# A change to a kernel

A Trainium2 kernel in raw Bass. Each change is traced through the code before it is run; then its result is given, and at the end why.

## The inputs

From the reference program:

~~~python
kernel_name = 'mk_seq_preln_d1_jaxref_r8_72e79f'
~~~

The reference program's inputs, by name, type and shape:

~~~text
L0_attn_x: float32 [2, 1024, 128]
L0_attn_W_attn: float32 [128, 384]
L0_attn_b_attn: float32 [384]
L0_attn_W_proj: float32 [128, 128]
L0_attn_b_proj: float32 [128]
L0_ffn_Wg: float32 [8, 128]
L0_ffn_W1: float32 [8, 512, 128]
L0_ffn_b1: float32 [8, 512]
L0_ffn_Wo: float32 [128, 256]
L0_ffn_bo: float32 [128]
~~~

## The kernel

This version passes the check below. Parts that the changes do not touch are left out, as marked.

~~~python
import concourse.bass as bass
from concourse import mybir
from contextlib import ExitStack
F32 = mybir.dt.float32
F32R = mybir.dt.float32r
U32 = mybir.dt.uint32
ALU = mybir.AluOpType
ACT = mybir.ActivationFunctionType
AX = mybir.AxisListType
P = 128
B, T, C = 2, 1024, 128
H, DH = 16, 8
WIN, POOLED, LEVELS = 64, 8, 4
NB = T // WIN
GH = 4
NG = H // GH
UNITS = B * NG
LK = LEVELS * POOLED
GK = GH * (LK - POOLED)
TT = T // P
SLOTS = 3
HR = GH * DH
VC = HR + GH
SR = SLOTS * HR
E, HID = 8, 256
TOPK = 2
LN_EPS, GATE_EPS = 1e-5, 1e-9
QSCALE = 1.0 / float(DH) ** 0.5
PAD = WIN
C_IDENT = 0
C_BAND = C_IDENT + P
C_POOLM = C_BAND + WIN
POOLC = sum(P // (POOLED << l) for l in range(LEVELS))
C_VMASK = C_POOLM + POOLC
C_DEN = C_VMASK + HR
C_IOTA = C_DEN + GH
C_HEAD = C_IOTA + E
C_BARRED = C_HEAD + GH
C_COLS = C_BARRED + WIN
def shape_constants(np):
# ... lines 41 to 45 left out
    weight = POOLED * 2.0 ** ((np.arange(P) % LK) // POOLED)
    at = C_POOLM
# ... lines 48 to 52 left out
    for j in range(GH):
        c[j * LK:(j + 1) * LK, C_VMASK + j * DH:C_VMASK + (j + 1) * DH] = weight[:LK, None]
        c[j * LK:(j + 1) * LK, C_DEN + j] = weight[:LK]
# ... lines 56 to 60 left out
    def paired(w, bias):
        rows = np.array(w, np.float32)
        rows[C - 1] = bias
        last = np.array(np.broadcast_to(w[C - 1], w.shape), np.float32)
        last[C - 1] = 0.0
        return rows, last
    def by_row(w):
        w = np.array(w, np.float32)
        for t in range(2):
            part = w[..., t * C:(t + 1) * C]
            part[...] = part.reshape(part.shape[:-1] + (NG, GH, DH)).swapaxes(-1, -3).reshape(part.shape).copy()
        return w
# ... lines 73 to 81 left out
GENERAL = {"xT", "pl", "qd", "kd", "k0", "qk", "kp", "v", "pv", "guard", "shiftT", "shiftR", "proj", "x2T", "gatelog", "hidT", "y"}
ACT_LAST = {"v", "hidT", "shiftR"}
ACT_FIRST = {"xT", "qk", "kp", "x2T", "qd", "kd", "k0"}
APART = {"k0"}
LAG = 3
GUARD_AT = [4, 3, 2, 2, 2, 2, 2]
DIRECT = [0, 1, 2, 4]
HEADS_BY_DVE = [("heads", u, j) for u in DIRECT for j in (2, 3)]
SPU = 2 + NB // 2
def schedule():
# ... lines 92 to 95 left out
    unmasked, local, norms = [], [], []
    def mask():
        s.append(("mask",) + unmasked.pop(0))
    def attend():
        u, k = local.pop(0)
        s.append(("out", u, k))
        if k % 4 == 1:
            s.extend(norms)
            norms.clear()
        if k % 4 == 3:
            norms.append(("values", u, k // 4))
        if k == NB // 2 - 1:
            norms.append(("norm", u))
# ... lines 109 to 121 left out
    for i, (u, at) in enumerate([(4, 6), (4, 8), (5, 6), (5, 8), (6, 5), (6, 7), (7, 0), (7, 1)]):
# ... lines 123 to 165 left out
SCHEDULE = schedule()
GEN = [s for s in SCHEDULE if s[0] in GENERAL]
GEN_AT = {s: n for n, s in enumerate(GEN)}
GEN_FIRST = [5, 6, 7, 0, 1, 2, 4, 5, 6, 7, 2, 1, 6, 7]
GEN_BANK = GEN_FIRST + [5 + n % 3 for n in range(len(GEN) - len(GEN_FIRST))]
GEN_PREV = [max([m for m in range(n) if GEN_BANK[m] == GEN_BANK[n]], default=None) for n in range(len(GEN))]
GEN_LAST = {b: max(n for n in range(len(GEN_FIRST)) if GEN_FIRST[n] == b) for b in (0, 1, 2, 4)}
SCORE_BANKS = 3
HID_BANKS = 5
P_RING = 5
SIG_RING, TMP_RING = 3, 5
LAST_BY_PE = 2
LAST_EXPERTS = [(B * TT - 1, e) for e in range(E - LAST_BY_PE, E)]
STAGES = 2
BARRED_BY_PE = (2, 5)
IDLE = {("xT", 0, 0): 22, ("guard", 0, 0): 4, ("score", 0, 0): 2}
IDLE_POOLING = 4
LN_TILES = TT // 2
def build(nc, x_d, wqkv_d, wproj_d, bproj_d, wg_d, w1_d, wo_d, bo_d, const_d, out_d):
    ctx = ExitStack()
    with ctx:
        def sb(name, shape, dt=F32):
            return ctx.enter_context(nc.sbuf_tensor(name, shape, dt))
        def sem(name):
            return ctx.enter_context(nc.semaphore(name))
        const = sb("const", [P, C_COLS])
# ... lines 192 to 195 left out
        attT = sb("attT", [P, T])
        denom = sb("denom", [P, T])
# ... lines 198 to 204 left out
        dcomp = sb("dcomp", [P, P])
        stage = denom[WIN:WIN + VC, :]
        q_dram = [nc.dram_tensor(f"q_rows{b}", (SLOTS * P, T), F32).ap() for b in range(B)]
        k_dram = [nc.dram_tensor(f"k_rows{b}", (2 * P, T), F32).ap() for b in range(B)]
        r_dram = [nc.dram_tensor(f"r_rows{b}", (H, T), F32).ap() for b in range(B)]
        p_dram = [nc.dram_tensor(f"p_rows{b}", (SLOTS * P, NB * LK), F32).ap() for b in range(B)]
# ... lines 211 to 220 left out
        vwin = sb("vwin", [P, NB, C])
        vpool = [sb(f"vpool{b}", [P, NB, NG, VC]) for b in range(B)]
        rden = vpool[0][:, :, :, :].rearrange("p c g d -> p (c g d)")[:, 0:T]
# ... lines 224 to 229 left out
        vaug = [sb(f"vaug{i}", [P, NB // 2, GH, VC]) for i in range(2)]
        work = sb("work", [P, P_RING * 512 + 2 * NB * WIN])
        prob = [work[:, i * 512:(i + 1) * 512].rearrange("p (c j q) -> p c j q", c=2, j=GH) for i in range(P_RING)]
        probp = [work[:, P_RING * 512 + i * T:P_RING * 512 + (i + 1) * T].rearrange("p (c q) -> p c q", q=WIN) for i in range(2)]
# ... lines 234 to 268 left out
        zeros = sb("zeros", [P, 1])
        yout = [sb(f"yout{i}", [P, C]) for i in range(2)]
        bank = [ctx.enter_context(nc.psum_tensor(f"bank{i}", [P, 512], F32)) for i in range(8)]
        def gen_bank(step):
            return bank[GEN_BANK[GEN_AT[step]]]
        x_in = [sem(f"x_in{b}") for b in range(3)]
# ... lines 275 to 279 left out
        den_in, rden_ready, rden_in = sem("den_in"), sem("rden_ready"), sem("rden_in")
        zeros_ready, queries_blank, keys_blank, blank_act = sem("zeros_ready"), sem("queries_blank"), sem("keys_blank"), sem("blank_act")
# ... lines 282 to 288 left out
        gen_dve = sem("gen_dve")
        gen_act = sem("gen_act")
# ... lines 291 to 302 left out
        value_in = sem("value_in")
        score_full, exp_done, out_done, norm_done, vaug_ready = (sem(n) for n in ("score_full", "exp_done", "out_done", "norm_done", "vaug_ready"))
# ... lines 305 to 311 left out
        def wait_gen_done(eng, step):
            before = GEN[:GEN_AT[step] + 1]
            if step[0] in APART:
                eng.wait_ge(k0_done, sum(s[0] in APART for s in before))
            elif step[0] in ACT_LAST:
                eng.wait_ge(gen_act, sum(s[0] in ACT_LAST for s in before))
            else:
                eng.wait_ge(gen_dve, sum(s[0] not in ACT_LAST and s[0] not in APART for s in before))
        def barred_by_pe(lo):
            return lo % (NB // 2) in BARRED_BY_PE
        def wait_prob(eng, lo):
            if barred_by_pe(lo):
                eng.wait_ge(exp_done, lo // (NB // 2) * SPU + 2 + lo % (NB // 2) + 1)
            else:
                eng.wait_ge(mask_done, sum(not barred_by_pe(k) for k in range(lo + 1)))
        def wait_gen_full(eng, step):
            eng.wait_ge(gen_full, GEN_AT[step] + 1)
        def wait_gen_hi(eng, step):
            eng.wait_ge(gen_hi, sum(s[0] in ACT_FIRST for s in GEN[:GEN_AT[step] + 1]))
        def wait_unit_loads(eng, u, *sems):
            for pair, counts in sems:
                eng.wait_ge(pair[u % 2], 16 * sum(counts[u % 2:u + 1:2]))
        def head_columns(eng, u, j):
            wait_gen_done(eng, ("kd", u))
            if u >= 2:
                eng.wait_ge(score_full, (u - 2) * SPU + 2)
            out = pkm[u % 2][0:SR, :, j, :]
            src = pks[:, :].bitcast(F32).rearrange("p (c k) -> p c k", k=LK)
            mine = const[0:SR, C_HEAD + j:C_HEAD + j + 1]
            if ("heads", u, j) in HEADS_BY_DVE:
                eng.tensor_scalar(out, src, mine, None, ALU.mult).then_inc(pkm_ready, 1)
            else:
                eng.activation(out, src, ACT.Copy, scale=mine).then_inc(pkm_ready, 1)
        QST, KST, QMK = (qst_in, [0, 3, 3, 3, 3, 1, 1, 1]), (kst_in, [0, 3, 3, 3, 2, 2, 2, 2]), (qmk_in, [GH] * UNITS)
        SHIFT, SHIFT_HEADS = (shift_in, [0] + [1] * (UNITS - 1)), (shift_heads_in, [1] * UNITS)
        PKM = (pkm_in, [0 if u in DIRECT else GH for u in range(UNITS)])
        block = ctx.enter_context(nc.Block())
        @block.sync
        def _(sp):
# ... lines 351 to 360 left out
            def move(dst, src):
                return sp.dma_start(dst.bitcast(F32), src.bitcast(F32))
            def load_w1(n):
                if n >= STAGES:
                    sp.wait_ge(w1_ready, n - STAGES + 1)
                sp.dma_start(w1_stage[n % STAGES][:, :, :], w1_d[:, n]).then_inc(w1_in[n % STAGES], 16)
            def spill(dst, src, loaded):
                move(dst, src).then_inc(loaded, 16)
            def spill_queries(b):
                wait_gen_done(sp, ("qk", b, 0, 1))
                spill(q_dram[b][0:P, :], q_hi, q_spilled[b])
                spill(q_dram[b][P:SLOTS * P, :].rearrange("(n p) t -> p n t", n=2), arena[:, 0:2, :], q_spilled[b])
            def spill_keys(b):
                wait_gen_done(sp, ("qk", b, 1, 1))
                spill(k_dram[b].rearrange("(n p) t -> p n t", n=2), arena[:, 2:4, :], k_spilled[b])
            def spill_pooled(b):
                wait_gen_done(sp, ("kp", b))
                spill(p_dram[b][2 * P:SLOTS * P, :], kpool_hi, p_spilled[b])
                spill(p_dram[b][0:2 * P, :].rearrange("(n p) t -> p n t", n=2), kpool[:, :, :], p_spilled[b])
# ... lines 380 to 392 left out
            def load_pooled(u):
                b, g, s = u // NG, u % NG, u % 2
                sp.wait_ge(p_spilled[b], 32)
                sp.wait_ge(score_full, (u - 2) * SPU + 2)
                for j in range(GH):
                    sp.dma_start(pkm[s][j:SR:GH, :, j, :].bitcast(F32),
                                 p_dram[b][GH * j + g:SLOTS * P:GH * NG, :].rearrange("r (c k) -> r c k", k=LK)).then_inc(pkm_in[s], 16)
            def load_keys(u):
                b, g, s = u // NG, u % NG, u % 2
                if u >= 2:
                    sp.wait_ge(score_full, (u - 1) * SPU)
                if u < NG:
                    wait_gen_done(sp, ("qk", 0, 1, 1))
                    for n, src in enumerate((k_hi, k_lo, k_hi)):
                        move(kst[s][n * HR:(n + 1) * HR, PAD:], src[g:P:NG, :]).then_inc(kst_in[s], 16)
                    return
                sp.wait_ge(k_spilled[b], 16)
                sp.dma_start(kst[s][0:2 * HR, PAD:].bitcast(F32), k_dram[b][g:2 * P:NG, :]).then_inc(kst_in[s], 16)
                sp.dma_start(kst[s][2 * HR:SR, PAD:].bitcast(F32), k_dram[b][g:P:NG, :]).then_inc(kst_in[s], 16)
            def load_head_queries(u):
                b, g, s = u // NG, u % NG, u % 2
# ... lines 414 to 416 left out
                elif u <= NG:
                    wait_unit_loads(sp, u, QST)
                    if u == 1:
                        sp.wait_ge(blank_act, 3)
# ... lines 421 to 425 left out
            def gather_outputs(u):
                g = u % NG
                rows = slice(g * HR, (g + 1) * HR)
                sp.wait_ge(norm_done, u + 1)
                if u == NG:
                    wait_gen_full(sp, ("proj", 0, 1))
                    sp.wait_ge(rden_in, 16)
                sp.dma_start(dcomp[rows, :], stage[HR:VC, :]).then_inc(den_in, 16)
                sp.dma_start(attT[rows, :], stage[0:HR, :]).then_inc(value_in, 16)
            def load_reciprocals(b):
                sp.wait_ge(rden_ready, b + 1)
                if b:
                    sp.wait_ge(spread_done, 2)
                else:
                    sp.wait_ge(out_done, 8 * NG)
                sp.dma_start(r_dram[b], dcomp[:, :]).then_inc(r_spilled, 16)
                sp.wait_ge(r_spilled, 16 * (b + 1))
                sp.dma_start(rden, r_dram[b].unsqueeze(1).broadcast_to([H, DH, T])).then_inc(rden_in, 16)
            load_head_queries(0)
            load_queries(1)
# ... lines 446 to 482 left out
        def _(gp):
            steps = [0]
            def then(ins):
                steps[0] += 1
                ins.then_inc(pool_step, 1)
                gp.wait_ge(pool_step, steps[0])
            then(gp.memset(nhalf[:, :], -0.5))
            def rstd_of(n):
                cols = slice(LN_TILES * (n % 2), LN_TILES * (n % 2 + 1))
                gp.wait_ge(veps_ready, n + 1)
                gp.tensor_tensor(rstd[:, cols], veps[:, cols], nhalf[:, cols], ALU.pow).then_inc(rstd_ready, 1)
                if n >= 2 * B:
                    gp.wait_ge(rstd_ready, n + 1)
                    then(gp.tensor_tensor(nmr[:, cols], mv[:, cols, 0], rstd[:, cols], ALU.mult))
                    gp.tensor_scalar(nmr[:, cols], nmr[:, cols], -1.0, None, ALU.mult).then_inc(nmr_ready, 1)
            def add_bproj(b):
                gp.wait_ge(xn_ready, 2 * (b + 1))
                gp.wait_ge(late_in, 80)
                gp.tensor_tensor(xres[:, b * TT:(b + 1) * TT, :], xres[:, b * TT:(b + 1) * TT, :],
                                 bproj_b[:, :].unsqueeze(1).broadcast_to([P, TT, C]), ALU.add).then_inc(xb_ready, 1)
            def values_of(hu):
                u, h = hu // 2, hu % 2
                b, g = u // NG, u % NG
                if hu >= 2:
                    gp.wait_ge(out_done, 4 * (hu - 1))
                half = NB // 2
                for j in range(GH):
                    c0 = (g * GH + j) * DH
                    ins = gp.tensor_copy(vaug[hu % 2][:, :, j, j * DH:(j + 1) * DH], vwin[:, h * half:(h + 1) * half, c0:c0 + DH])
                ins.then_inc(vaug_ready, 1)
            def blank_queries(i):
                gp.memset(qmk[i][:, :, :].bitcast(F32), 0.0).then_inc(queries_blank, 1)
            def low_wqkv():
                gp.wait_ge(wqkv_high, 2)
                gp.wait_ge(xn_ready, 2)
                gp.tensor_tensor(w3_lo[:, :, :, :], w3, w3_hi[:, :, :, :].bitcast(F32), ALU.subtract).then_inc(wqkv_ready, 1)
                gp.tensor_tensor(wqkv_lo[:, :], wqkv[:, 0, :], wqkv_hi[:, :].bitcast(F32), ALU.subtract).then_inc(wqkv_ready, 1)
            def constants():
                gp.wait_ge(const_in, 16)
                gp.tensor_copy(ident_r[:, :], ident)
                gp.tensor_copy(bar, const[:, C_BARRED:C_BARRED + WIN]).then_inc(bar_ready, 1)
                for b in range(B):
                    ins = gp.tensor_copy(vpool[b][:, :, :, HR:VC].rearrange("p c g d -> p (c g) d"),
                                         const[:, C_DEN:C_DEN + GH].unsqueeze(1).broadcast_to([P, NB * NG, GH]))
                then(ins)
                for i in range(2):
                    gp.tensor_copy(pkm[i][SR:SR + 2 * GH, :, :, :],
                                   const[SR:SR + 2 * GH, C_HEAD:C_HEAD + GH].unsqueeze(1).unsqueeze(3).broadcast_to([2 * GH, NB, GH, LK])).then_inc(heads_ready, 1)
                    gp.wait_ge(heads_ready, i + 1)
            def half_windows(b, n):
                wait_gen_done(gp, ("v", b, n))
                k = 4 if n == 0 else 3
                if n == 0 and b:
                    gp.wait_ge(vaug_ready, UNITS)
                    gp.wait_ge(xb_ready, 1)
                    gp.wait_ge(rstd_ready, 2 * B)
                elif b == 0 and n:
                    gp.wait_ge(vaug_ready, 1)
                then(gp.tensor_copy(vwin[WIN:P, 8 * n:8 * n + 7:2, :], vwin[0:WIN, 8 * n + 1:8 * n + 8:2, :]))
                then(gp.tensor_copy(vwin[0:WIN, 8 * n + 2:8 * n + 2 * k + 1:2, :], vwin[WIN:P, 8 * n + 1:8 * n + 2 * k:2, :]))
            def whole_wqkv():
                gp.wait_ge(wqkv_in, 16)
                gp.tensor_tensor(wqkv[:, 0, :], wqkv[:, 0, :], wqkv[:, 1, :], ALU.subtract).then_inc(wqkv_whole, 1)
# ... lines 546 to 552 left out
            for i in range(2):
                gp.wait_ge(blank_act, 1 + i)
                for j in range(GH):
                    ins = gp.memset(vaug[i][:, :, j, HR + j:HR + j + 1], 1.0)
            then(ins)
            then(gp.memset(vwin[0:WIN, 0, :], 0.0))
            n_ln = 2
            def whole_w1(n):
                st = w1_stage[n % STAGES]
                gp.wait_ge(w1_in[n % STAGES], 16 * (n // STAGES + 1))
                gp.tensor_tensor(st[:, 0, :], st[:, 0, :], st[:, 1, :], ALU.subtract).then_inc(w1_whole, 1)
            adds = 0
            for step in SCHEDULE:
                if step[0] == "values":
                    hu = 2 * step[1] + step[2]
                    if hu + 2 < 2 * UNITS:
                        values_of(hu + 2)
                elif step[0] == "stat2" or (step[0] == "stat" and step[1] == 1):
# ... lines 571 to 576 left out
                elif step[0] == "v":
                    _, b, n = step
                    half_windows(b, n)
                    if b == 0:
                        values_of(n)
# ... lines 582 to 591 left out
        def _(act):
            act.dma_start(wqkv, wqkv_d).then_inc(wqkv_in, 16)
            act.wait_ge(zeros_ready, 1)
            def blank_values(i):
                act.activation(vaug[i][:, :, :, :].rearrange("p c j d -> p (c j d)"), zeros[:, 0:1].broadcast_to([P, NB // 2 * GH * VC]),
                               ACT.Copy).then_inc(blank_act, 1)
            for i in range(2):
                blank_values(i)
            act.wait_ge(wqkv_whole, 1)
            act.activation(wqkv_hi[:, :], wqkv[:, 0, :], ACT.Copy).then_inc(wqkv_high, 1)
            act.activation(w3_hi[:, :, :, :], w3, ACT.Copy).then_inc(wqkv_high, 1)
            act.activation(wk3[:, :, :, :], wqkv[:, 0, C:2 * C].rearrange("p (r g) -> p g r", g=NG)[:, 0:NG - 1, :].unsqueeze(2)
                           .broadcast_to([P, NG - 1, SLOTS, HR]), ACT.Copy).then_inc(wqkv_high, 1)
            act.activation(qmk[1][:, :, :], zeros[:, 0:1].unsqueeze(2).broadcast_to([P, GH, T]), ACT.Copy).then_inc(blank_act, 1)
            sc = lo = hn = 0
            for step in SCHEDULE:
# ... lines 608 to 638 left out
                elif kind == "shift load":
# ... lines 640 to 646 left out
                    else:
                        wait_gen_done(act, ("shiftT", u))
                        if u == 1:
                            act.wait_ge(blank_act, 3)
# ... lines 651 to 654 left out
                elif kind == "kp":
                    b = step[1]
                    wait_gen_full(act, step)
                    if b:
                        act.wait_ge(p_spilled[0], 32)
                    act.activation(kpool_hi, gen_bank(step)[:, :], ACT.Copy).then_inc(gen_hi, 1)
                elif kind == "v":
                    _, b, n = step
                    wait_gen_full(act, step)
                    if b:
                        act.wait_ge(vaug_ready, UNITS)
                    full = gen_bank(step)[:, :].rearrange("p (w c) -> p w c", w=4)
                    act.activation(vwin[:, 8 * n + 1:8 * n + 8:2, :], full, ACT.Copy).then_inc(gen_act, 1)
                elif kind == "w1":
# ... lines 669 to 672 left out
                    elif n == 4:
                        act.wait_ge(pkm_ready, GH * len(DIRECT))
                    act.activation(w1T_hi[n], w1_stage[n % STAGES][:, 0, :], ACT.Copy).then_inc(w1_high, 1)
                elif kind == "x2T":
                    _, b, n = step
# ... lines 678 to 689 left out
                elif kind == "score":
                    _, u, i = step
                    act.wait_ge(score_full, sc + 1)
                    if i < 2:
                        if u >= 2:
                            act.wait_ge(out_done, 8 * (u - 1))
                        act.activation(probp[u % 2][:, 8 * i:8 * (i + 1), :],
                                       bank[sc % SCORE_BANKS][:, :].rearrange("p (c q) -> p c q", q=WIN), ACT.Exp).then_inc(exp_done, 1)
                    else:
                        if lo >= P_RING:
                            act.wait_ge(out_done, lo - P_RING + 1)
                        act.activation(prob[lo % P_RING][:, :, :, :],
                                       bank[sc % SCORE_BANKS][:, :].rearrange("p (c j q) -> p c j q", c=2, j=GH), ACT.Exp).then_inc(exp_done, 1)
                        lo += 1
                    sc += 1
                elif kind == "norm":
                    u = step[1]
                    ob = bank[3 + u % 2]
                    act.wait_ge(out_done, 8 * (u + 1))
                    if u:
                        act.wait_ge(den_in, 16 * u)
                        act.wait_ge(value_in, 16 * u)
                    for e in range(2):
                        ins = act.activation(stage[:, :].rearrange("p (k e q) -> p k e q", e=2, q=WIN)[:, :, e, :],
                                             ob[64 * e:64 * e + VC, :].rearrange("p (k q) -> p k q", q=WIN), ACT.Copy)
                    ins.then_inc(norm_done, 1)
# ... lines 716 to 718 left out
                elif kind == "hidden":
                    act.wait_ge(hid_full, hn + 1)
                    if hn == 0:
                        act.wait_ge(out_done, 8 * UNITS)
                    if hn >= SIG_RING:
                        act.wait_ge(hid_done, hn - SIG_RING + 1)
                    act.activation(sig[hn % SIG_RING][:, :], bank[hn % HID_BANKS][:, HID:2 * HID], ACT.Sigmoid).then_inc(sig_done, 1)
                    hn += 1
                elif kind == "hidT":
# ... lines 728 to 734 left out
        def _(dve):
            steps = [0]
            def then(ins):
                steps[0] += 1
                ins.then_inc(dve_step, 1)
                dve.wait_ge(dve_step, steps[0])
# ... lines 741 to 755 left out
            def normalise(tiles):
                o = LN_TILES * (lns[1] % 2)
                lns[1] += 1
                dve.wait_ge(rstd_ready, lns[1])
                for i, t in enumerate(tiles):
                    ins = dve.tensor_scalar(xnorm[:, t, 0:C - 1], xres[:, t, 0:C - 1], mv[:, o + i, 0:1], rstd[:, o + i:o + i + 1], ALU.subtract, ALU.mult)
                return ins
            def tiles_of(b, n):
                return range(b * TT + 4 * n, b * TT + 4 * n + 4)
# ... lines 765 to 805 left out
            for step in SCHEDULE:
# ... lines 807 to 847 left out
                elif kind == "qk":
                    _, b, t, n = step
                    cols = slice(512 * n, 512 * (n + 1))
                    dve.scalar_tensor_tensor(arena[:, 2 * t + 1, cols], bk[:, :], (QSCALE, 1.0)[t],
                                             arena[:, 2 * t, cols].bitcast(F32), ALU.mult, ALU.subtract).then_inc(gen_dve, 1)
                elif kind == "kp":
                    dve.tensor_tensor(kpool_lo, bk[:, :], kpool_hi.bitcast(F32), ALU.subtract).then_inc(gen_dve, 1)
                elif kind == "pv":
                    _, b, m = step
                    dve.tensor_tensor(vpool[b][:, 4 * m:4 * m + 4, :, 0:HR].rearrange("p c g (j d) -> p (c g) j d", j=GH),
                                      bk[:, 0:4 * HR].rearrange("p (n d) -> p n d", d=DH).unsqueeze(2).broadcast_to([P, 4 * NG, GH, DH]),
                                      const[:, C_VMASK:C_VMASK + HR].rearrange("p (j d) -> p j d", j=GH).unsqueeze(1)
                                      .broadcast_to([P, 4 * NG, GH, DH]), ALU.mult).then_inc(gen_dve, 1)
                elif kind == "guard":
                    _, u, m = step
                    if u and m == 0:
                        dve.wait_ge(shift_ready, u)
                        wait_gen_full(dve, ("shiftT", u - 1) if u > 1 else ("shiftR", 1))
                    dve.tensor_reduce(nshift[:, :, :].rearrange("p j i -> p i j")[:, 4 * m:4 * m + 4, :],
                                      bk[:, 0:4 * GK].rearrange("p (i j k) -> p i j k", i=4, j=GH), AX.X, ALU.max, negate=True).then_inc(gen_dve, 1)
                elif kind == "shift":
                    u = step[1]
# ... lines 870 to 880 left out
                elif kind == "mask":
                    _, u, k = step
                    if not barred_by_pe(lo):
                        dve.wait_ge(exp_done, u * SPU + 2 + k + 1)
                        tile = prob[lo % P_RING][:, :, :, :].rearrange("p c j q -> p (c j) q")
                        dve.tensor_tensor(tile, tile, band.unsqueeze(1).broadcast_to([P, 2 * GH, WIN]), ALU.min).then_inc(mask_done, 1)
                    lo += 1
                elif kind == "rden":
                    dve.wait_ge(den_in, 16 * NG * (step[1] + 1))
                    dve.reciprocal(dcomp[:, :], dcomp[:, :]).then_inc(rden_ready, 1)
                elif kind == "spread":
                    _, b, h = step
                    cols = slice(512 * h, 512 * (h + 1))
                    dve.wait_ge(value_in, 16 * NG * (b + 1))
                    dve.wait_ge(rden_in, 16 * (b + 1))
                    dve.tensor_tensor(attT[:, cols], attT[:, cols], rden[:, cols], ALU.mult).then_inc(spread_done, 1)
                elif kind == "proj":
                    _, b, n = step
                    tiles = slice(b * TT + 4 * n, b * TT + 4 * n + 4)
                    dve.wait_ge(xb_ready, b + 1)
                    dve.tensor_tensor(xres[:, tiles, :], xres[:, tiles, :], bk[:, :].rearrange("p (t c) -> p t c", t=4), ALU.add)\
                       .then_inc(gen_dve, 1)
                elif kind == "stat2":
                    _, b, n = step
# ... lines 905 to 952 left out
        def _(pe):
            def split3(out, lhs, rhs, start=True, stop=True):
                pe.matmul(out, lhs[0], rhs[0], start=start, stop=False)
                pe.matmul(out, lhs[0], rhs[1], start=False, stop=False)
                return pe.matmul(out, lhs[1], rhs[0], start=False, stop=stop)
# ... lines 958 to 960 left out
            for step in SCHEDULE:
# ... lines 962 to 1085 left out
                elif kind == "score":
# ... lines 1087 to 1104 left out
                    else:
# ... lines 1106 to 1117 left out
                        for k in range(2):
                            c = 2 * (i - 2) + k
                            ins = pe.matmul(out[:, k * 256:(k + 1) * 256], kst[s][0:SR + 2, c * WIN:c * WIN + P],
                                            qmk[s][0:SR + 2, :, c * WIN:(c + 1) * WIN], start=not barred, stop=(k == 1 or not barred))
                    ins.then_inc(score_full, 1)
                    sc += 1
                elif kind == "out":
                    _, u, k = step
                    hu = 2 * u + k // 4
                    ob = bank[3 + u % 2]
                    wait_prob(pe, lo)
                    if k % 4 == 0:
                        pe.wait_ge(vaug_ready, hu + 1)
                    if k == 0 and u >= 2:
                        pe.wait_ge(norm_done, u - 1)
                    if k == 0 and u == 1:
                        wait_gen_done(pe, GEN[GEN_LAST[4]])
                    if k % 2 == 0 and u % NG == 0:
                        wait_gen_done(pe, ("pv", u // NG, k // 2))
                    o = [ob[64 * e:64 * e + VC, k * WIN:(k + 1) * WIN] for e in range(2)]
                    for j in range(GH):
                        for e in range(2):
                            pe.matmul(o[e], vaug[hu % 2][:, (2 * k + e) % 8, j, :], prob[lo % P_RING][:, e, j, :], start=(j == 0), stop=False)
                    for e in range(2):
                        c = 2 * k + e
                        ins = pe.matmul(o[e], vpool[u // NG][:, c, u % NG, :], probp[u % 2][:, c, :], start=False, stop=True)
                    ins.then_inc(out_done, 1)
                    lo += 1
                elif kind == "hidden":
# ... lines 1147 to 1150 left out
                    elif hn == 0:
                        pe.wait_ge(exp_done, UNITS * SPU)
                    elif hn == SCORE_BANKS:
                        pe.wait_ge(norm_done, UNITS)
# ... lines 1155 to 1164 left out
def kernel(**inputs):
# ... lines 1166 to 1170 left out
    for name, a in weights_by_input(np, inputs).items():
        arrays[name] = np.ascontiguousarray(a)
        args.append(nc.dram_tensor(name, arrays[name].shape, mybir.dt.from_np(arrays[name].dtype), kind="ExternalInput").ap())
    args.append(nc.dram_tensor("out", (B, T, C), F32, kind="ExternalOutput").ap())
# ... lines 1175 to 1178 left out
~~~

## The check

Each version is built for the chip and then run in the instruction-level simulator with its race detector on. The run must end, and the outputs must be finite and agree with the reference within bounds. A version can fail by a data race, a semaphore race, a deadlock, NaN or inf, wrong values, a read of memory that it has not written, or a refusal by the build. The simulator fills memory that was never written with NaN and refuses most reads of bytes that still belong to an earlier tile. The race detector takes semaphore waits and drains, with what follows from them, as order. Queue order serves between TensorE's matmuls and transposes, except in the row-tile case below; on another engine it does not order a compute instruction's write after an earlier compute instruction's read, whatever the distance. It also counts as data races, when nothing orders them, two engines on one PSUM bank and 32-partition quadrant, reads included; two matmuls from different row tiles of one tiling mode into one bank and quadrant; and two Pool instructions in which different Q7 cores both read or both write the same 16 partitions, the cores being counted from each operand's start partition. A wait on an engine's compute instruction covers its earlier compute instructions. Most reads of SBUF or PSUM bytes last written under another tensor's name are refused, padding included.

## Change 1, to the kernel above

~~~diff
--- before.py
+++ after.py
@@ -20,7 +20,8 @@
 TT = T // P
 SLOTS = 3
 HR = GH * DH
-VC = HR + GH
+VC = DH + 1
+QR = P // GH
 SR = SLOTS * HR
 E, HID = 8, 256
 TOPK = 2
@@ -31,9 +32,8 @@
 C_BAND = C_IDENT + P
 C_POOLM = C_BAND + WIN
 POOLC = sum(P // (POOLED << l) for l in range(LEVELS))
-C_VMASK = C_POOLM + POOLC
-C_DEN = C_VMASK + HR
-C_IOTA = C_DEN + GH
+C_WEIGHT = C_POOLM + POOLC
+C_IOTA = C_WEIGHT + 1
 C_HEAD = C_IOTA + E
 C_BARRED = C_HEAD + GH
 C_COLS = C_BARRED + WIN
@@ -50,9 +50,7 @@
         for i in range(P // n):
             c[i * n:(i + 1) * n, at] = 1.0 / n
             at += 1
-    for j in range(GH):
-        c[j * LK:(j + 1) * LK, C_VMASK + j * DH:C_VMASK + (j + 1) * DH] = weight[:LK, None]
-        c[j * LK:(j + 1) * LK, C_DEN + j] = weight[:LK]
+    c[:, C_WEIGHT] = weight
     c[:, C_IOTA:C_IOTA + E] = np.arange(E)
     for r in range(SR + 2 * GH):
         c[r, C_HEAD + r % GH] = 1.0
@@ -103,9 +101,7 @@
             s.extend(norms)
             norms.clear()
         if k % 4 == 3:
-            norms.append(("values", u, k // 4))
-        if k == NB // 2 - 1:
-            norms.append(("norm", u))
+            norms.append(("norm", u, k // 4))
     beside = {
         0: {0: [("v", 0, 0)], 1: [("v", 0, 1), ("kd", 1)], 2: [*[("heads", 1, j) for j in range(GH)], ("pv", 0, 0)], 3: [("pv", 0, 1)],
             4: [("qk", 0, 1, 0)], 5: [("qk", 0, 1, 1), ("pv", 0, 2)], 6: [("kp", 0)], 7: [("pv", 0, 3)]},
@@ -194,7 +190,7 @@
         xres = sb("xres", [P, B * TT, C])
         xnorm = sb("xnorm", [P, B * TT, C])
         attT = sb("attT", [P, T])
-        denom = sb("denom", [P, T])
+        stage = [sb(f"stage{i}", [P, T]) for i in range(2)]
         wqkv = sb("wqkv_sb", [P, 2, 3 * C])[:, :, :]
         wqkv_parts = sb("wqkv_parts", [P, 2, 3 * C], F32R)
         wqkv_hi, wqkv_lo = (wqkv_parts[:, n, :] for n in range(2))
@@ -203,7 +199,7 @@
         wk3 = sb("wk3", [P, NG - 1, SLOTS, HR])
         w3 = wqkv[:, 0, 0:2 * C].rearrange("p (t r g) -> p t r g", t=2, g=NG)[:, :, :, 0].unsqueeze(2).broadcast_to([P, 2, SLOTS, HR])
         dcomp = sb("dcomp", [P, P])
-        stage = denom[WIN:WIN + VC, :]
+        rden = sb("rden", [P, T])[:, :]
         q_dram = [nc.dram_tensor(f"q_rows{b}", (SLOTS * P, T), F32).ap() for b in range(B)]
         k_dram = [nc.dram_tensor(f"k_rows{b}", (2 * P, T), F32).ap() for b in range(B)]
         r_dram = [nc.dram_tensor(f"r_rows{b}", (H, T), F32).ap() for b in range(B)]
@@ -218,16 +214,16 @@
         q_hi, q_lo, k_hi, k_lo = (arena[:, n, :] for n in range(4))
         kpool = sb("kpool", [P, 2, NB * LK], F32R)
         kpool_hi, kpool_lo = kpool[:, 0, :], kpool[:, 1, :]
-        vwin = sb("vwin", [P, NB, C])
-        vpool = [sb(f"vpool{b}", [P, NB, NG, VC]) for b in range(B)]
-        rden = vpool[0][:, :, :, :].rearrange("p c g d -> p (c g d)")[:, 0:T]
+        vwin_flat = [sb(f"vwin{b}", [P, NB * H * VC + QR - VC]) for b in range(B)]
+        vwin = [v[:, 0:NB * H * VC].rearrange("p (c h d) -> p c h d", h=H, d=VC) for v in vwin_flat]
+        vpool_flat = [sb(f"vpool{b}", [P, NB * NG * VC + QR - VC]) for b in range(B)]
+        vpool = [v[:, 0:NB * NG * VC].rearrange("p (c g d) -> p c g d", g=NG, d=VC) for v in vpool_flat]
         qst = [sb(f"qst{i}", [P, T], F32R) for i in range(2)]
         qmk = [sb(f"qmk{i}", [P, GH, T], F32R) for i in range(2)]
         kst = [sb(f"kst{i}", [P, PAD + T], F32R) for i in range(2)]
         pks_whole = sb("pks", [P, NB * LK], F32R)
         pks = pks_whole[0:SR, :]
         pkm = [sb(f"pkm{i}", [P, NB, GH, LK], F32R) for i in range(2)]
-        vaug = [sb(f"vaug{i}", [P, NB // 2, GH, VC]) for i in range(2)]
         work = sb("work", [P, P_RING * 512 + 2 * NB * WIN])
         prob = [work[:, i * 512:(i + 1) * 512].rearrange("p (c j q) -> p c j q", c=2, j=GH) for i in range(P_RING)]
         probp = [work[:, P_RING * 512 + i * T:P_RING * 512 + (i + 1) * T].rearrange("p (c q) -> p c q", q=WIN) for i in range(2)]
@@ -301,7 +297,7 @@
         pkm_in = [sem(f"pkm_in{i}") for i in range(2)]
         q_spilled, k_spilled, p_spilled = ([sem(f"{n}_spilled{b}") for b in range(B)] for n in ("q", "k", "p"))
         value_in = sem("value_in")
-        score_full, exp_done, out_done, norm_done, vaug_ready = (sem(n) for n in ("score_full", "exp_done", "out_done", "norm_done", "vaug_ready"))
+        score_full, exp_done, out_done, norm_done, windows_ready = (sem(n) for n in ("score_full", "exp_done", "out_done", "norm_done", "windows_ready"))
         spread_done, r_spilled = sem("spread_done"), sem("r_spilled")
         w1_whole, w1_high, w1_ready = sem("w1_whole"), sem("w1_high"), sem("w1_ready")
         wg_ready = sem("wg_ready")
@@ -417,7 +413,7 @@
                 elif u <= NG:
                     wait_unit_loads(sp, u, QST)
                     if u == 1:
-                        sp.wait_ge(blank_act, 3)
+                        sp.wait_ge(blank_act, 1)
                 for j in range(GH):
                     if u <= NG:
                         move(qmk[s][j:SR:GH, j, :], qst[s][j:SR:GH, :]).then_inc(qmk_in[s], 16)
@@ -426,18 +422,18 @@
             def gather_outputs(u):
                 g = u % NG
                 rows = slice(g * HR, (g + 1) * HR)
-                sp.wait_ge(norm_done, u + 1)
+                sp.wait_ge(norm_done, 2 * (u + 1))
                 if u == NG:
                     wait_gen_full(sp, ("proj", 0, 1))
                     sp.wait_ge(rden_in, 16)
-                sp.dma_start(dcomp[rows, :], stage[HR:VC, :]).then_inc(den_in, 16)
-                sp.dma_start(attT[rows, :], stage[0:HR, :]).then_inc(value_in, 16)
+                st = stage[u % 2]
+                sp.dma_start(dcomp[rows, :], st[DH:P:QR, :]).then_inc(den_in, 16)
+                for j in range(GH):
+                    sp.dma_start(attT[g * HR + j * DH:g * HR + (j + 1) * DH, :], st[j * QR:j * QR + DH, :]).then_inc(value_in, 16)
             def load_reciprocals(b):
                 sp.wait_ge(rden_ready, b + 1)
                 if b:
                     sp.wait_ge(spread_done, 2)
-                else:
-                    sp.wait_ge(out_done, 8 * NG)
                 sp.dma_start(r_dram[b], dcomp[:, :]).then_inc(r_spilled, 16)
                 sp.wait_ge(r_spilled, 16 * (b + 1))
                 sp.dma_start(rden, r_dram[b].unsqueeze(1).broadcast_to([H, DH, T])).then_inc(rden_in, 16)
@@ -500,16 +496,6 @@
                 gp.wait_ge(late_in, 80)
                 gp.tensor_tensor(xres[:, b * TT:(b + 1) * TT, :], xres[:, b * TT:(b + 1) * TT, :],
                                  bproj_b[:, :].unsqueeze(1).broadcast_to([P, TT, C]), ALU.add).then_inc(xb_ready, 1)
-            def values_of(hu):
-                u, h = hu // 2, hu % 2
-                b, g = u // NG, u % NG
-                if hu >= 2:
-                    gp.wait_ge(out_done, 4 * (hu - 1))
-                half = NB // 2
-                for j in range(GH):
-                    c0 = (g * GH + j) * DH
-                    ins = gp.tensor_copy(vaug[hu % 2][:, :, j, j * DH:(j + 1) * DH], vwin[:, h * half:(h + 1) * half, c0:c0 + DH])
-                ins.then_inc(vaug_ready, 1)
             def blank_queries(i):
                 gp.memset(qmk[i][:, :, :].bitcast(F32), 0.0).then_inc(queries_blank, 1)
             def low_wqkv():
@@ -522,8 +508,8 @@
                 gp.tensor_copy(ident_r[:, :], ident)
                 gp.tensor_copy(bar, const[:, C_BARRED:C_BARRED + WIN]).then_inc(bar_ready, 1)
                 for b in range(B):
-                    ins = gp.tensor_copy(vpool[b][:, :, :, HR:VC].rearrange("p c g d -> p (c g) d"),
-                                         const[:, C_DEN:C_DEN + GH].unsqueeze(1).broadcast_to([P, NB * NG, GH]))
+                    gp.memset(vpool_flat[b][:, NB * NG * VC:], 0.0)
+                    ins = gp.tensor_copy(vpool[b][:, :, :, DH], const[:, C_WEIGHT:C_WEIGHT + 1].unsqueeze(2).broadcast_to([P, NB, NG]))
                 then(ins)
                 for i in range(2):
                     gp.tensor_copy(pkm[i][SR:SR + 2 * GH, :, :, :],
@@ -533,13 +519,11 @@
                 wait_gen_done(gp, ("v", b, n))
                 k = 4 if n == 0 else 3
                 if n == 0 and b:
-                    gp.wait_ge(vaug_ready, UNITS)
                     gp.wait_ge(xb_ready, 1)
                     gp.wait_ge(rstd_ready, 2 * B)
-                elif b == 0 and n:
-                    gp.wait_ge(vaug_ready, 1)
-                then(gp.tensor_copy(vwin[WIN:P, 8 * n:8 * n + 7:2, :], vwin[0:WIN, 8 * n + 1:8 * n + 8:2, :]))
-                then(gp.tensor_copy(vwin[0:WIN, 8 * n + 2:8 * n + 2 * k + 1:2, :], vwin[WIN:P, 8 * n + 1:8 * n + 2 * k:2, :]))
+                then(gp.tensor_copy(vwin[b][WIN:P, 8 * n:8 * n + 7:2, :, :], vwin[b][0:WIN, 8 * n + 1:8 * n + 8:2, :, :]))
+                gp.tensor_copy(vwin[b][0:WIN, 8 * n + 2:8 * n + 2 * k + 1:2, :, :], vwin[b][WIN:P, 8 * n + 1:8 * n + 2 * k:2, :, :]).then_inc(windows_ready, 1)
+                gp.wait_ge(windows_ready, 2 * b + n + 1)
             def whole_wqkv():
                 gp.wait_ge(wqkv_in, 16)
                 gp.tensor_tensor(wqkv[:, 0, :], wqkv[:, 0, :], wqkv[:, 1, :], ALU.subtract).then_inc(wqkv_whole, 1)
@@ -550,12 +534,11 @@
             rstd_of(1)
             low_wqkv()
             constants()
-            for i in range(2):
-                gp.wait_ge(blank_act, 1 + i)
-                for j in range(GH):
-                    ins = gp.memset(vaug[i][:, :, j, HR + j:HR + j + 1], 1.0)
+            for b in range(B):
+                gp.memset(vwin_flat[b][:, NB * H * VC:], 0.0)
+                gp.memset(vwin[b][0:WIN, 0, :, 0:DH], 0.0)
+                ins = gp.memset(vwin[b][:, :, :, DH], 1.0)
             then(ins)
-            then(gp.memset(vwin[0:WIN, 0, :], 0.0))
             n_ln = 2
             def whole_w1(n):
                 st = w1_stage[n % STAGES]
@@ -563,11 +546,7 @@
                 gp.tensor_tensor(st[:, 0, :], st[:, 0, :], st[:, 1, :], ALU.subtract).then_inc(w1_whole, 1)
             adds = 0
             for step in SCHEDULE:
-                if step[0] == "values":
-                    hu = 2 * step[1] + step[2]
-                    if hu + 2 < 2 * UNITS:
-                        values_of(hu + 2)
-                elif step[0] == "stat2" or (step[0] == "stat" and step[1] == 1):
+                if step[0] == "stat2" or (step[0] == "stat" and step[1] == 1):
                     rstd_of(n_ln)
                     n_ln += 1
                 elif step == ("guard", 4, 0):
@@ -577,8 +556,6 @@
                 elif step[0] == "v":
                     _, b, n = step
                     half_windows(b, n)
-                    if b == 0:
-                        values_of(n)
                 elif step[0] == "w1":
                     whole_w1(step[1])
                 elif step[0] == "hidden" and step[2] > 0 and step[1:] not in LAST_EXPERTS:
@@ -592,11 +569,6 @@
         def _(act):
             act.dma_start(wqkv, wqkv_d).then_inc(wqkv_in, 16)
             act.wait_ge(zeros_ready, 1)
-            def blank_values(i):
-                act.activation(vaug[i][:, :, :, :].rearrange("p c j d -> p (c j d)"), zeros[:, 0:1].broadcast_to([P, NB // 2 * GH * VC]),
-                               ACT.Copy).then_inc(blank_act, 1)
-            for i in range(2):
-                blank_values(i)
             act.wait_ge(wqkv_whole, 1)
             act.activation(wqkv_hi[:, :], wqkv[:, 0, :], ACT.Copy).then_inc(wqkv_high, 1)
             act.activation(w3_hi[:, :, :, :], w3, ACT.Copy).then_inc(wqkv_high, 1)
@@ -647,7 +619,7 @@
                     else:
                         wait_gen_done(act, ("shiftT", u))
                         if u == 1:
-                            act.wait_ge(blank_act, 3)
+                            act.wait_ge(blank_act, 1)
                         if u == 2:
                             wait_unit_loads(act, 0, SHIFT_HEADS)
                         act.dma_start(qst[s][SR:SR + 2 * GH, :].bitcast(F32), nshiftT[:, :].bitcast(F32)).then_inc(shift_in[s], 16)
@@ -661,10 +633,8 @@
                 elif kind == "v":
                     _, b, n = step
                     wait_gen_full(act, step)
-                    if b:
-                        act.wait_ge(vaug_ready, UNITS)
-                    full = gen_bank(step)[:, :].rearrange("p (w c) -> p w c", w=4)
-                    act.activation(vwin[:, 8 * n + 1:8 * n + 8:2, :], full, ACT.Copy).then_inc(gen_act, 1)
+                    full = gen_bank(step)[:, :].rearrange("p (w h d) -> p w h d", w=4, d=DH)
+                    act.activation(vwin[b][:, 8 * n + 1:8 * n + 8:2, :, 0:DH], full, ACT.Copy).then_inc(gen_act, 1)
                 elif kind == "w1":
                     n = step[1]
                     act.wait_ge(w1_whole, n + 1)
@@ -703,16 +673,12 @@
                         lo += 1
                     sc += 1
                 elif kind == "norm":
-                    u = step[1]
-                    ob = bank[3 + u % 2]
-                    act.wait_ge(out_done, 8 * (u + 1))
-                    if u:
-                        act.wait_ge(den_in, 16 * u)
-                        act.wait_ge(value_in, 16 * u)
-                    for e in range(2):
-                        ins = act.activation(stage[:, :].rearrange("p (k e q) -> p k e q", e=2, q=WIN)[:, :, e, :],
-                                             ob[64 * e:64 * e + VC, :].rearrange("p (k q) -> p k q", q=WIN), ACT.Copy)
-                    ins.then_inc(norm_done, 1)
+                    _, u, h = step
+                    act.wait_ge(out_done, 8 * u + 4 * (h + 1))
+                    if u >= 2:
+                        act.wait_ge(den_in, 16 * (u - 1))
+                        act.wait_ge(value_in, 16 * GH * (u - 1))
+                    act.activation(stage[u % 2][:, 512 * h:512 * (h + 1)], bank[3 + h][:, :], ACT.Copy).then_inc(norm_done, 1)
                 elif kind == "gate" and step[2] == 0:
                     act.wait_ge(gsub_ready, step[1] + 1)
                     act.activation(gexp[:, :, :], gexp[:, :, :], ACT.Exp).then_inc(gexp_ready, 1)
@@ -854,10 +820,8 @@
                     dve.tensor_tensor(kpool_lo, bk[:, :], kpool_hi.bitcast(F32), ALU.subtract).then_inc(gen_dve, 1)
                 elif kind == "pv":
                     _, b, m = step
-                    dve.tensor_tensor(vpool[b][:, 4 * m:4 * m + 4, :, 0:HR].rearrange("p c g (j d) -> p (c g) j d", j=GH),
-                                      bk[:, 0:4 * HR].rearrange("p (n d) -> p n d", d=DH).unsqueeze(2).broadcast_to([P, 4 * NG, GH, DH]),
-                                      const[:, C_VMASK:C_VMASK + HR].rearrange("p (j d) -> p j d", j=GH).unsqueeze(1)
-                                      .broadcast_to([P, 4 * NG, GH, DH]), ALU.mult).then_inc(gen_dve, 1)
+                    dve.tensor_scalar(vpool[b][:, 4 * m:4 * m + 4, :, 0:DH], bk[:, 0:4 * HR].rearrange("p (c g d) -> p c g d", g=NG, d=DH),
+                                      const[:, C_WEIGHT:C_WEIGHT + 1], None, ALU.mult).then_inc(gen_dve, 1)
                 elif kind == "guard":
                     _, u, m = step
                     if u and m == 0:
@@ -891,7 +855,7 @@
                 elif kind == "spread":
                     _, b, h = step
                     cols = slice(512 * h, 512 * (h + 1))
-                    dve.wait_ge(value_in, 16 * NG * (b + 1))
+                    dve.wait_ge(value_in, 16 * GH * NG * (b + 1))
                     dve.wait_ge(rden_in, 16 * (b + 1))
                     dve.tensor_tensor(attT[:, cols], attT[:, cols], rden[:, cols], ALU.mult).then_inc(spread_done, 1)
                 elif kind == "proj":
@@ -1123,24 +1087,27 @@
                     sc += 1
                 elif kind == "out":
                     _, u, k = step
-                    hu = 2 * u + k // 4
-                    ob = bank[3 + u % 2]
+                    b, g, hu = u // NG, u % NG, 2 * u + k // 4
+                    ob = bank[3 + hu % 2]
                     wait_prob(pe, lo)
-                    if k % 4 == 0:
-                        pe.wait_ge(vaug_ready, hu + 1)
-                    if k == 0 and u >= 2:
-                        pe.wait_ge(norm_done, u - 1)
-                    if k == 0 and u == 1:
+                    if k % 4 == 0 and g == 0:
+                        pe.wait_ge(windows_ready, 2 * b + k // 4 + 1)
+                    if k % 4 == 0 and hu >= 2:
+                        pe.wait_ge(norm_done, hu - 1)
+                    if hu == 1 and k == 4:
                         wait_gen_done(pe, GEN[GEN_LAST[4]])
-                    if k % 2 == 0 and u % NG == 0:
-                        wait_gen_done(pe, ("pv", u // NG, k // 2))
-                    o = [ob[64 * e:64 * e + VC, k * WIN:(k + 1) * WIN] for e in range(2)]
-                    for j in range(GH):
-                        for e in range(2):
-                            pe.matmul(o[e], vaug[hu % 2][:, (2 * k + e) % 8, j, :], prob[lo % P_RING][:, e, j, :], start=(j == 0), stop=False)
+                    if k % 2 == 0 and g == 0:
+                        wait_gen_done(pe, ("pv", b, k // 2))
                     for e in range(2):
                         c = 2 * k + e
-                        ins = pe.matmul(o[e], vpool[u // NG][:, c, u % NG, :], probp[u % 2][:, c, :], start=False, stop=True)
+                        cols = slice(c % 8 * WIN, (c % 8 + 1) * WIN)
+                        for j in range(GH):
+                            at = (c * H + g * GH + j) * VC
+                            pe.matmul(ob[j * QR:(j + 1) * QR, cols], vwin_flat[b][:, at:at + QR], prob[lo % P_RING][:, e, j, :],
+                                      start=True, stop=False)
+                        for j in range(GH):
+                            rows, at = slice(j * QR, (j + 1) * QR), (c * NG + g) * VC
+                            ins = pe.matmul(ob[rows, cols], vpool_flat[b][rows, at:at + QR], probp[u % 2][rows, c, :], start=False, stop=True)
                     ins.then_inc(out_done, 1)
                     lo += 1
                 elif kind == "hidden":
@@ -1151,7 +1118,7 @@
                     elif hn == 0:
                         pe.wait_ge(exp_done, UNITS * SPU)
                     elif hn == SCORE_BANKS:
-                        pe.wait_ge(norm_done, UNITS)
+                        pe.wait_ge(norm_done, 2 * UNITS)
                     if hn == 0:
                         pe.wait_ge(w1_ready, E)
                     if e == 0 and t % TT == 0:
~~~

### Trace

1. Hunks in order.
 - Constants: VC 36→9, QR=32; C_VMASK and C_DEN become one column, C_WEIGHT.
 - schedule: ("values") gone, ("norm", u, h) per half.
 - Buffers: `denom` out; `stage[0..1]`, own `rden`, `vwin_flat[b]`, `vpool_flat[b]` in; `vaug` out.
 - Semaphores: `vaug_ready`→`windows_ready`; `blank_act` total 3→1.
 - SP: `gather_outputs` makes one `den_in` and four `value_in` DMAs; `load_reciprocals` loses a wait.
 - Pool: `values_of` gone, pads zeroed, ones column. ACT: `blank_values` gone, v and norm rewritten. DVE: pv is `tensor_scalar`, spread count ×GH.
 - PE: out uses 32-row outputs per head, banks 3+hu%2; hidden waits norm_done 2*UNITS.

2. Constants. `weight` already has period LK=32 over 128 rows, so `c[:, C_WEIGHT]` gives row j*32+k the old value of `weight[:LK]`. C_IOTA, C_HEAD and C_BARRED follow by name. The rest of shape_constants is left out.

3. Space. Old denom 4096 + vwin 8192 + vpool 18432 + vaug 9216 = 39936 bytes per partition. New stage 8192 + rden 4096 + vwin 18616 + vpool 4792 = 35696. The total shrinks.

4. Do 32-column weight slices run out of bounds? `at = (c * H + g * GH + j) * VC` is at most 255*9=2295, end 2327; size is 2304+23=2327. For vpool 63*9+32=599; size 576+23=599. Both end exactly at the tensor.

5. Are all those columns written before PE reads them? Unit 0 has g=0: head 3 reads columns 27..58 of a 144-column window, inside window c. Windows 0..7 come from ACT v(0,0), `half_windows(0,0)`, the zeroed lower window 0 and the ones memset. PE waits `windows_ready` >= 1; Pool's earlier memsets are covered. Head 13 in unit 3 crosses to window c+1 (117+32=149), but unit 0 k=4 already waited for 2, so windows 8..15 exist. The pad is memset under the `vwin_flat` name. Vpool at g=0 spans 32 of 36 columns of its own c; pv m=k//2 is waited. At g=1, c=15 it reaches the zeroed pad. No unwritten read.

6. Window copies. n=0 writes upper 0,2,4,6 and lower 2,4,6,8; n=1 writes upper 8..14 and lower 10,12,14. All windows are filled, column 8 included. ACT writes `0:DH`, Pool's memset column DH: disjoint bytes, so order between them is not needed. PE unit 0, k<4 reads nothing at window 8. The first copy is followed by a wait, the second by `gp.wait_ge(windows_ready, ...)`. Both batches have their own buffer and `values_of` is gone, so the dropped waits on vaug_ready protected nothing that remains.

7. DVE pv: output [P,4,4,8], input [P,4,4,8], scalar [P,1]; one PSUM input. Rows j*32.. carry head j, as the old mask selected. Legal and equal. The PE side of pv is left out.

8. PE accumulation. For each e, four matmuls with K=128, M=32 and start=True go to quadrants 0..3; then four with K=32 at rows 32j go to quadrant j, start=False, same columns. The Trainium skill's PSUM page says the first clear covers bank × quadrant only, and the columns just written have the bit set, so the second adds. The next e clears bits of finished groups only. Could row tiles collide? Row tile j always writes quadrant j, so two different row tiles of the 32-row mode never share a quadrant; start partitions 0/32/64/96 are legal. Rows 32j..+7 are values, row 32j+8 the denominator.

9. Bank reuse. out(u, k=0), hu=2u, waits norm_done >= 2u-1, that is norm(u-1,0) for the same bank 3. hu=3 waits 2, norm(0,1), bank 4. hu=1 waits GEN_LAST[4]. Norm(u,0) is queued at k=3 and emitted at k=5, norm(u,1) at the next unit's k=1, both before the waits on them. Hidden waits 16 of 16. Norm (u,h) waits out_done 8u+4(h+1). ACT reads bank 3+h while PE works on the other. No cycle seen; the flush at the end of schedule is left out.

10. Other semaphores. `blank_act` is raised once by the qmk[1] blank and waited at 1. `rden` no longer aliases vpool, so the removed out_done wait was only for that; b=1 keeps spread_done 2. `value_in` totals 64 per unit, spread waits 256 and 512.

11. Stage reuse. Norm on ACT: `if u >= 2: act.wait_ge(den_in, 16 * (u - 1))` and `value_in, 16 * GH * (u - 1)`. For u=2 these are 16 and 64, meant to be gather(0). What else can have raised them? Gather(1) is issued after `sp.wait_ge(norm_done, 4)`, which norm(1,1) provides. Norm(1,·) has u<2 and waits for no gather. ACT executes norm(1,1) well before norm(2,0), so gather(1) may be in flight when ACT waits.

12. Is gather(0) finished before gather(1) starts? SP's printed gather code waits on norm_done only. The only printed waiters of den_in are norm and rden (64 and 128), of value_in norm and spread (256, 512). None observes gather(0) before gather(1) is issued. The DMA page states that completion is not FIFO per issuing engine, and that two DMAs in flight on one semaphore can meet a wait early; it asks for one semaphore per in-flight slot. So den_in 16 can be made partly of gather(1)'s increments while gather(0) still reads `stage[0]`.

13. Did the old code have this? Old norm(u) waited 16*u, every gather issued so far, and the next gather needed that norm; the count was unambiguous. Loads with two slots use `pair[u % 2]`. The new `stage` has two slots with a single `den_in` and `value_in`. At u=3 the wait is 32 with gather(2) possibly outstanding; at u=7 it is 96 with gather(6) outstanding. The fault recurs.

14. Gather shapes: `st[DH:P:QR, :]` is rows 8,40,72,104, 4096 elements into dcomp's 32×128; attT pieces are 8×1024 each. The partition step is on dim 0 and legal.

15. Weighing. Arithmetic, bounds, banks and initial writes close. What stays open is the norm wait at u=2, which increments of gather(0) or gather(1) can meet; the consequent overwrite of `stage[0]` is a data race behind it. Forecast: a semaphore race on den_in or value_in, met first at norm(2,0). The remaining doubt is whether the left-out SP lines order the two gathers.

Verdict before the run: it fails with a semaphore race (chance of passing: 30 in 100).

### Result

The version failed with a semaphore race.

~~~text
SemaphoreRace: Activation (I-937) waits for semaphore $112 den_in >= 16, which can be met by SP (I-113) (incremented it to 16) and also by SP (I-129) (incremented it to 32): on hardware the wait may pass after either.
~~~

## Trying a fix

Steps 11 and 12 found it: Activation I-937 is the den_in >= 16 wait of norm(2, 0); SP I-113 and I-129 are likely gathers 0 and 1. A repair can order successive gathers for den_in and value_in alike; waits in gather_outputs do so and keep both stages.

~~~diff
--- before.py
+++ after.py
@@ -428,4 +428,7 @@
                     sp.wait_ge(rden_in, 16)
                 st = stage[u % 2]
+                if u:
+                    sp.wait_ge(den_in, 16 * u)
+                    sp.wait_ge(value_in, 16 * GH * u)
                 sp.dma_start(dcomp[rows, :], st[DH:P:QR, :]).then_inc(den_in, 16)
                 for j in range(GH):
~~~

Gather(u) now starts only after gathers 0 to u-1 have raised den_in to 16*u and value_in to 64*u, so its increments come after those that every norm, rden or spread wait counts. No buffer, semaphore or total changes. SP waits only for DMAs it has issued, so no cycle arises if the left-out calls run in unit order. A second fault behind the first, in the new bank or window order, is the main doubt. Chance of passing: 82 in 100.

The patched version passed the check.

The run confirms that the SP waits remove the race on `den_in`, and that no other fault showed behind it; the version was not run on a chip. The pass also covers `value_in`, though no run tested that wait alone. The patch adds more order than needed: SP holds back gather(u), and whatever it issues later, until the earlier gathers have landed. A semaphore pair per slot, as in `pair[u % 2]`, would let two gathers be in flight; the rden and spread waits would then have to count both pairs. The words "every norm, rden or spread wait" before the run are too wide: they hold for each such wait that leaves gather(u) out, while the other waits count its increments themselves.

## Why change 1 failed

Between DMAs that raise one semaphore, an increment that a wait does not count is safe when it is ordered after that wait, or after the increments that the wait counted; it races when it is ordered after neither. That is the tools' rule for waits for at least a count. Before the change `if u:` with `16 * u` awaited every issued gather. A run on a chip could go wrong: the count may be mixed from both gathers, and ACT could then overwrite `stage[0]` while gather(0) still reads it (not run).

The trace in hindsight. The trace's verdict was right, and steps 11 and 12 decided it. Step 12 overstates one point: "SP's printed gather code waits on norm_done only". Gather(4) also has `wait_gen_full(sp, ("proj", 0, 1))` and `sp.wait_ge(rden_in, 16)`; for gathers 0 and 1 the words hold. The counts 16 and 64 at u=2, 32 at u=3 and 96 at u=7 recount correctly. The result settles the doubt about left-out SP lines: they do not order the two gathers. Step 9 leaned on the left-out flush of the norms, and step 7 noted that the PE side of pv is left out; the patched version leaves both alone and passed.

To carry over. When a single staging buffer becomes two slots drained by DMAs, check whether the refill wait still counts every DMA issued so far on that semaphore. If a DMA that the wait does not count is ordered neither after that wait nor after the increments that the wait counts, the count is ambiguous: give each slot its own semaphore, or supply one of these two orders.
